# A change to a kernel

A Trainium2 kernel in raw Bass. Each change is traced through the code before it is run; then its result is given, and at the end why.

## The inputs

From the reference program:

~~~python
kernel_name = 'mk_seq_postln_d1_jaxref_r8_f984d6'
_drawn_inputs = setup_inputs
def setup_inputs(seed: int=0):
    np.random.seed(seed)
    _w = jnp.asarray
    def _L0_attn_setup():
        import jax, jax.numpy as jnp
        import numpy as np
        B, T, C = (2, 256, 128)
        NH = 16
        HD = C // NH
        def build_alibi_bias(n_head, max_len):
            slopes = jnp.arange(1, n_head + 1, dtype=jnp.float32) / n_head
            ar = jnp.arange(max_len, dtype=jnp.float32)
            return slopes[:, None, None] * (ar[None, None, :] - ar[None, :, None])
        key = jax.random.key(seed)
        ks = jax.random.split(key, 7)
        s = 0.02
        return {'x': jax.random.normal(ks[0], (B, T, C), dtype=jnp.float32), 'q_w': jax.random.normal(ks[1], (C, C), dtype=jnp.float32) * s, 'q_b': jnp.zeros((C,), dtype=jnp.float32), 'kv_w': jax.random.normal(ks[2], (C, 2 * C), dtype=jnp.float32) * s, 'kv_b': jnp.zeros((2 * C,), dtype=jnp.float32), 'o_w': jax.random.normal(ks[3], (C, C), dtype=jnp.float32) * s, 'o_b': jnp.zeros((C,), dtype=jnp.float32)}
    _L0_attn_in = _L0_attn_setup()
    def _L0_ffn_setup():
        import jax, jax.numpy as jnp
        import numpy as np
        TOP_K = 2
        def _ffn(x, gw, uw, dw):
            return jax.nn.silu(x @ gw.T) * (x @ uw.T) @ dw.T
        key = jax.random.key(seed)
        ks = jax.random.split(key, 8)
        w = lambda k, shape: jax.random.normal(k, shape, jnp.float32) * 0.02
        return dict(x=jax.random.normal(ks[0], (4, 256, 128), jnp.float32), gate_w=w(ks[1], (8, 128)), expert_gate=w(ks[2], (8, 352, 128)), expert_up=w(ks[3], (8, 352, 128)), expert_down=w(ks[4], (8, 128, 352)), shared_gate=w(ks[5], (352, 128)), shared_up=w(ks[6], (352, 128)), shared_down=w(ks[7], (128, 352)))
    _L0_ffn_in = _L0_ffn_setup()
    _d = {'L0_attn_x': _L0_attn_in['x'], 'L0_attn_q_w': _L0_attn_in['q_w'], 'L0_attn_q_b': _L0_attn_in['q_b'], 'L0_attn_kv_w': _L0_attn_in['kv_w'], 'L0_attn_kv_b': _L0_attn_in['kv_b'], 'L0_attn_o_w': _L0_attn_in['o_w'], 'L0_attn_o_b': _L0_attn_in['o_b'], 'L0_ffn_gate_w': _L0_ffn_in['gate_w'], 'L0_ffn_expert_gate': _L0_ffn_in['expert_gate'], 'L0_ffn_expert_up': _L0_ffn_in['expert_up'], 'L0_ffn_expert_down': _L0_ffn_in['expert_down'], 'L0_ffn_shared_gate': _L0_ffn_in['shared_gate'], 'L0_ffn_shared_up': _L0_ffn_in['shared_up'], 'L0_ffn_shared_down': _L0_ffn_in['shared_down']}
    _x0 = _d['L0_attn_x']
    _d['L0_attn_x'] = jax.random.normal(jax.random.fold_in(jax.random.key(seed), 1), (16, 512, 128), dtype=_x0.dtype)
    del _x0
    return _d
def setup_inputs(seed=0):
    import zlib
    import numpy as np
    out = dict(_drawn_inputs(seed))
    spreads = {'L0_attn_q_b': (0.0, 0.8), 'L0_attn_kv_b': (0.0, 0.351), 'L0_attn_o_b': (0.0, 0.1)}
    factors = {'L0_attn_q_w': 8.0,
     'L0_ffn_gate_w': 8.0,
     'L0_ffn_expert_gate': 8.0,
     'L0_ffn_expert_up': 8.0,
     'L0_ffn_expert_down': 8.0,
     'L0_ffn_shared_gate': 5.908,
     'L0_ffn_shared_up': 5.853,
     'L0_ffn_shared_down': 5.877}
    for name, (base, spread) in spreads.items():
        noise = np.random.default_rng([zlib.crc32(name.encode()), seed]).standard_normal(out[name].shape)
        drawn = base * np.exp(spread * noise) if base else spread * noise
        out[name] = jnp.asarray(drawn.astype(out[name].dtype))
    for name, factor in factors.items():
        out[name] = (out[name] * factor).astype(out[name].dtype)
    return out
~~~

## The kernel

This version passes the check below. Parts that the changes do not touch are left out, as marked.

~~~python
from contextlib import ExitStack
import concourse.bass as bass
import numpy as np
# ... lines 4 to 9 stand in the diff
ACT = mybir.ActivationFunctionType
AX = mybir.AxisListType
P = 128
B, T, C = 16, 512, 128
NH, HD = 16, 8
QT = T // P
NTILE = B * QT
QUAD = 4
NQUAD = NH // QUAD
UNITS = 10
SB, MB = 2, 4
SEQ_UNITS = NQUAD * UNITS
MAXB = 40
PARTS = 3
PROD = PARTS * PARTS * HD
# ... lines 25 to 28 left out
VW = 32
SCALE = 1.0 / float(np.sqrt(HD))
NEG = -1.0e38
# ... lines 32 to 57 left out
class Step:
    def __init__(self, number, parity, every):
        self.number, self.parity, self.every = number, parity, every
    def has(self, off):
        return self.every or 0 <= self.number + off < B
    def first(self, off):
        return not self.every and self.number + off == 0
# ... lines 65 to 80 left out
def plan(g):
# ... lines 82 to 84 left out
    keyed = []
    for rank, items in enumerate((score, jobs, maxes)):
        lead = 0.5 if rank < 2 else 0.05
        keyed += [((n + lead) / len(items), rank, n, x) for n, x in enumerate(items)]
    if g == 3:
        early = {"m": 0.08, "mr": 0.25}
        keyed = [(early.get(x, a), r, n, x) for a, r, n, x in keyed]
    return [x for *_, x in sorted(keyed)]
READERS = {
# ... lines 94 to 109 left out
NE = 8
F = 352
FCH = [(j, min(P, F - j)) for j in range(0, F, P)]
NCH = len(FCH)
TURN = 4
CHUNKS = 2
CT = NTILE // CHUNKS
GROUPS = CHUNKS * NE
CSLOT = -(-(2 * CT + NE - 1) // TURN) * TURN
NSLOT = CHUNKS * CSLOT
def attention(nc, io, dram, keep):
    with ExitStack() as ctx:
        def sb(name, shape, dt=F32):
            return ctx.enter_context(nc.sbuf_tensor(name, shape, dt))
# ... lines 124 to 127 left out
        ident = sb("ident", [P, P])
# ... lines 129 to 142 left out
        xT = [sb(f"xT{n}", [P, T]) for n in range(2)]
        qstack = [sb(f"qstack{n}", [P, NH, T], BF16) for n in range(2)]
        kstack = [sb(f"kstack{n}", [P, NH, T], BF16) for n in range(2)]
# ... lines 146 to 168 left out
        x1_tiles = sb("x1_tiles", [P, QT, C])
        x1T = ynT
        scores = [ps(f"scores{n}") for n in range(SB)]
# ... lines 172 to 178 stand in the diff
        S = {n: sem(n) for n in names}
        n_const = [0]
        x_loaded = [S["x_loaded0"], S["x_loaded1"]]
        stack_loaded = [[sem(f"stack{n}_loaded{g}") for g in range(NQUAD)] for n in range(2)]
        def ready(eng, st, job):
            before = bank_before(st, job)
            if before:
                name, per, done = READERS[before[0]]
                eng.wait_ge(S[name], st.at(before[1], per, done))
# ... lines 188 to 195 left out
        with nc.Block() as block:
            @block.sync
            def _(sp):
                sp.wait_ge(S["zeros_set"], 1)
                def const(out, in_):
                    sp.dma_start(out, in_).then_inc(S["const_loaded"], 16)
                    n_const[0] += 16
# ... lines 203 to 207 left out
                const(wo[:], io["o_w"])
                const(vb[:], io["kv_b"][C:2 * C].unsqueeze(0).to_broadcast([P, C]))
                const(ob[:], io["o_b"].unsqueeze(0).to_broadcast([P, C]))
                with nc.allow_non_contiguous_dma(reason="biases by (width, head), and the router's weights transposed"):
# ... lines 212 to 220 stand in the diff
                    to_q, to_k = qstack[st.par(2)], kstack[st.par(2)]
                    rows = PARTS * HD
                    for a in range(PARTS):
                        sp.dma_start(to_q[a * rows:(a + 1) * rows, heads, :],
                                     src[0, a, :, heads, :].unsqueeze(0).to_broadcast([PARTS, HD, QUAD, T])
                                     .rearrange("c d h t -> c d (h t)")).then_inc(stack_loaded[st.par(2)][g], 16)
                    sp.dma_start(to_k[0:PROD, heads, :],
                                 src[1, :, :, heads, :].rearrange("a d h t -> (a d) (h t)").unsqueeze(0)
                                 .to_broadcast([PARTS, rows, QUAD * T])).then_inc(stack_loaded[st.par(2)][g], 16)
                def body(st):
                    if st.has(3):
                        if not st.first(3) and (st.every or st.number + 3 >= 2):
                            sp.wait_ge(S["xT_ps"], st.at(1, 1, 1))
                        sp.dma_start(xin[st.par(3)][:], io["x"][bass.ds(st.number + 3, 1)]
                                     .rearrange("b (i p) c -> p (b i) c", p=P)).then_inc(x_loaded[st.par(3)], 16)
                    if st.has(-1):
                        if not st.first(-1):
                            sp.wait_ge(S["z_ready"], st.at(-2, 1, 1))
                        sp.dma_start(xres[:], io["x"][bass.ds(st.number - 1, 1)]
                                     .rearrange("b (i p) c -> p (b i) c", p=P)).then_inc(S["xres_loaded"], 16)
                    if st.has(2):
                        sp.wait_ge(S["qk_low"], st.at(2, 2, 2))
# ... lines 243 to 268 left out
            def _(pe):
                pe.wait_ge(S["const_loaded"], n_const[0])
                pe.wait_ge(S["const_ready"], 9)
                def transposes(srcs, done):
                    for n, src in enumerate(srcs):
                        last = pe.transpose(misc[0:src.shape[1], n * P:(n + 1) * P], src, ident[:])
                    last.then_inc(S[done], 1)
                def job(st, name):
# ... lines 277 to 284 left out
                    elif name == "v":
                        for i in range(QT):
                            last = pe.matmul(misc[:, i * P:(i + 1) * P], xT[st.par(1)][:, i * P:(i + 1) * P],
# ... lines 288 to 301 left out
                    elif name == "o":
                        pe.wait_ge(S["ynT_ready"], st.at(-1, 1, 1))
                        for i in range(QT):
                            last = pe.matmul(misc[:, i * P:(i + 1) * P], ynT[:, i * P:(i + 1) * P], wo[:],
                                             start=True, stop=True)
                        last.then_inc(S["o_ps"], 1)
# ... lines 308 to 310 left out
                    elif name == "lg":
                        pe.wait_ge(S["x1T_ready"], st.at(-1, 1, 1))
                        for i in range(QT):
                            last = pe.matmul(misc[:, i * 8:(i + 1) * 8], x1T[:, i * P:(i + 1) * P], gw[:],
                                             start=True, stop=True)
                        last.then_inc(S["lg_ps"], 1)
# ... lines 317 to 322 stand in the diff
                            pe.wait_ge(stack_loaded[st.par(off)][head // QUAD], st.at_same(off, 64))
                    if n >= MB or not st.first(off):
                        pe.wait_ge(S["max_taken"], st.at(off, MAXB, n - MB + 1))
                    bank = maxed[n % MB]
# ... lines 327 to 333 left out
                    for h, i, col in blocks:
                        pe.matmul(bank[:, col:col + (i + 1) * P], q[0:MAX_ROW, h, i * P:(i + 1) * P],
                                  ks[0:MAX_ROW, h, 0:(i + 1) * P], start=True, stop=False)
                        last = pe.matmul(bank[:, col + i * P:col + (i + 1) * P], identb[:], causal[:],
                                         start=False, stop=True)
                    last.then_inc(S["max_ready"], 1)
                def unit(st, g, u):
# ... lines 341 to 345 left out
                    for hh in range(QUAD):
                        for kt in range(QT):
                            at, col, width = segment(hh, kt)
                            if at == u:
                                h = g * QUAD + hh
                                last = pe.matmul(scores[n % SB][:, col:col + width],
# ... lines 352 to 354 left out
                def weighted(st, off, g, k):
# ... lines 356 to 362 left out
                    for hh in range(QUAD):
                        at, col, width = segment(hh, kt)
                        last = pe.matmul(pv[hh * VW:(hh + 1) * VW, kt * P:T], vaug[st.par(off)][:, kt, g * QUAD + hh, :],
# ... lines 366 to 383 left out
            def _(act):
                def copy(out, in_, done, scale=1.0):
                    act.activation(out, in_, ACT.Copy, scale=scale).then_inc(S[done], 1)
                def job(st, name):
# ... lines 388 to 410 left out
                    elif name == "yn":
                        act.wait_ge(S["ynT_ps"], st.at(-1, 1, 1))
# ... lines 413 to 416 left out
                def body(st):
                    for g in range(NQUAD):
                        off, pg = (0, g - 1) if g else (-1, NQUAD - 1)
                        for item in plan(g):
                            if item.startswith("unit") and st.has(0):
                                u = int(item[4:])
                                act.wait_ge(S["unit_ready"], st.at(0, SEQ_UNITS, UNITS * g + u + 1))
                                if u == 0 and (g >= 2 or not st.first(0)):
                                    act.wait_ge(S["pv_ready"], st.at(0, 4, g - 1))
                                act.activation(probs[g % 2][:, u * T:(u + 1) * T],
                                               scores[(UNITS * g + u) % SB][:], ACT.Exp).then_inc(S["exp_done"], 1)
                            elif item == "pv3" and st.has(off):
                                act.wait_ge(S["pv_ready"], st.at(off, 4, pg + 1))
                                if st.every or st.number + off >= 2:
                                    act.wait_ge(S["y_ps"], st.at(off - 2, 4, 4))
# ... lines 432 to 437 stand in the diff
            def _(pool):
                pool.memset(zeros[:], 0.0).then_inc(S["zeros_set"], 1)
                pool.wait_ge(S["const_loaded"], n_const[0])
                pool.memset(minus_half[:], -0.5).then_inc(S["const_ready"], 1)
                pool.memset(eps[:], EPS).then_inc(S["const_ready"], 1)
                def body(st):
                    for g in range(NQUAD):
                        for item in plan(g):
# ... lines 446 to 454 left out
                            elif item in ("qr", "kr") and st.has(2):
                                w = "qk".index(item[0])
                                pool.wait_ge(S["qk_high"], st.at(2, 4, w + 3))
                                pool.tensor_tensor(parts[:, w, 2, :], rest[w][:], parts[:, w, 1, :],
                                                   ALU.subtract).then_inc(S["qk_low"], 1)
# ... lines 460 to 468 left out
                                pool.tensor_copy(keep["x1"][:, bass.ds((st.number - 1) * QT, QT), :],
                                                 x1_tiles[:]).then_inc(S["x1_kept"], 1)
# ... lines 471 to 477 left out
            def _(dve):
# ... lines 479 to 483 left out
                dve.tensor_scalar(qb_scaled[:], qb[:], SCALE, None, ALU.mult).then_inc(S["const_ready"], 1)
# ... lines 485 to 490 left out
                def job(st, name):
# ... lines 492 to 508 left out
                    elif name == "v":
# ... lines 510 to 512 left out
                        for i in range(QT):
                            ins = dve.tensor_tensor(
# ... lines 515 to 564 left out
                        dve.tensor_copy(keep["logits"][:, bass.ds((st.number - 1) * QT, QT), :],
                                        misc[:, 0:QT * 8].rearrange("p (i e) -> p i e", e=8)).then_inc(S["logits_kept"], 1)
# ... lines 567 to 594 left out
def routing_constants():
    before = bf16_bits(np.triu(np.ones((P, P), np.float32), 1))
    rank = np.arange(NE, 0, -1, dtype=np.float32)
    slot_row = np.repeat(np.arange(NSLOT, dtype=np.float32) % CSLOT * P, NE - 1).reshape(NSLOT, NE - 1)
# ... lines 599 to 604 left out
        self.kind, self.first, self.count, self.base = kind, first, count, base
# ... lines 606 to 617 left out
class TileStep:
    def __init__(self, seg, number, like):
        self.seg, self.number, self.like = seg, number, like
    def has(self, off):
        return 0 <= self.like + off < self.seg.count
    def ring(self, off, depth):
        return (self.like + off) % depth
# ... lines 625 to 630 left out
    def tile(self, off):
        return self.number + off + self.seg.base
# ... lines 633 to 648 left out
def experts(nc, io, dram, keep):
    with ExitStack() as ctx:
        def sb(name, shape, dt=F32):
            return ctx.enter_context(nc.sbuf_tensor("e_" + name, shape, dt))
        def ps(name):
# ... lines 654 to 673 stand in the diff
        ratio = sb("ratio", [P, NTILE])
        norm = sb("norm", [P, NTILE])
        prob = [sb("prob_best", [P, NTILE]), sb("prob_second", [P, NTILE])]
        weight = [sb("weight_best", [P, NTILE]), sb("weight_second", [P, NTILE])]
        counts = sb("counts", [P, GROUPS, CT])
        running = sb("running", [P, GROUPS, CT])
# ... lines 680 to 683 left out
        padded = sb("padded", [P, GROUPS])
        ends = sb("ends", [P, GROUPS])
        shift = sb("shift", [P, GROUPS])
# ... lines 687 to 705 stand in the diff
        minus_half = sb("minus_half", [P, 1])
        rstd = sb("rstd", [P, TURN])
        gate_ps = [ps(f"gate_ps{n}") for n in range(2)]
        up_ps = [ps(f"up_ps{n}") for n in range(2)]
# ... lines 710 to 723 stand in the diff
        with nc.Block() as block:
            @block.vector
            def _(dve):
                done = [0]
                def link(ins, name=None):
                    done[0] += 1
                    ins.then_inc(S["routed"], 1)
                    dve.wait_ge(S["routed"], done[0])
                    if name:
                        at_routed[name] = done[0]
                dve.memset(onesb[:], 1.0).then_inc(S["const_set"], 1)
# ... lines 735 to 741 stand in the diff
                for n, src in ((0, logits), (1, others)):
# ... lines 743 to 755 stand in the diff
                link(dve.tensor_tensor_scan(running[:].rearrange("p g t -> p (g t)"), ones_f[:],
                                            counts[:].rearrange("p g t -> p (g t)"), 0.0, ALU.mult, ALU.add))
                link(dve.tensor_tensor(start[:], running[:, :, 0], counts[:, :, 0], ALU.subtract))
                link(dve.tensor_tensor(group_n[:], running[:, :, CT - 1], start[:], ALU.subtract))
# ... lines 760 to 771 left out
                link(dve.tensor_tensor(running[:], running[:], shift[:].unsqueeze(2).to_broadcast([P, GROUPS, CT]), ALU.add))
                for c in range(CHUNKS):
                    tiles = slice(c * CT, (c + 1) * CT)
                    link(dve.tensor_tensor(place[:, tiles, :],
# ... lines 776 to 784 stand in the diff
                        k = st.ring(0, 2)
# ... lines 786 to 791 stand in the diff
                        dve.tensor_tensor(total[:, bass.ds(at, 1), :], y_ps[:, 0:C].unsqueeze(1),
                                          x1[:, bass.ds(at, 1), :], ALU.add).then_inc(S["y_taken"], 1)
                    if st.mixes(0):
# ... lines 795 to 799 left out
                        last = 4 * tile
                        for n in range(2):
                            if n:
                                dve.wait_ge(S["mix_step"], last + 1)
                            dve.scalar_tensor_tensor(mixed[:, slot:slot + 1, :], picked[:, slot, n:n + 1, :],
                                                     weight[n][:, bass.ds(tile, 1)],
                                                     mixed[:, slot:slot + 1, :] if n else total[:, bass.ds(tile, 1), :],
                                                     ALU.mult, ALU.add).then_inc(S["mix_step"], 1)
                        dve.wait_ge(S["mix_step"], last + 2)
                        dve.bn_stats(stats[:, slot, :], mixed[:, slot, :]).then_inc(S["mix_step"], 1)
                        dve.wait_ge(S["mix_step"], last + 3)
                        dve.sem_inc(S["stats_passed"], 1)
                        dve.bn_aggr(mean_var[:, slot, :], stats[:, slot, :]).then_inc(S["mix_step"], 1)
                        dve.wait_ge(S["mix_step"], last + 4)
                        dve.tensor_scalar(var_eps[:, slot:slot + 1], mean_var[:, slot, 1:2], EPS, None,
                                          ALU.add).then_inc(S["stats_ready"], 1)
                    if st.mixes(NORM_LAG):
                        slot, c = st.token_ring(NORM_LAG, TURN), st.token(NORM_LAG)
                        n = c + seg.mix_chunk * CT
                        dve.wait_ge(S["rstd_ready"], n + 1)
                        if st.like - seg.mix_at - NORM_LAG >= TURN or seg.mix_chunk:
                            dve.wait_ge(out_stored[slot], (n - slot) * (16 // TURN))
# ... lines 822 to 833 stand in the diff
                link(dve.reciprocal(prob[0][:], norm[:]))
                link(dve.tensor_tensor(prob[1][:], ratio[:], prob[0][:], ALU.mult))
                link(dve.tensor_tensor(norm[:], prob[0][:], prob[1][:], ALU.add))
                link(dve.tensor_scalar(norm[:], norm[:], 1e-20, None, ALU.add))
                link(dve.reciprocal(norm[:], norm[:]))
                for n in range(2):
                    link(dve.tensor_tensor(weight[n][:], prob[n][:], norm[:], ALU.mult))
# ... lines 841 to 854 stand in the diff
                    if st.has(3):
                        if seg.kind == ROUTED and st.like == -3:
                            sp.wait_ge(S[f"x_scattered{chunk}"], 32 * CT)
                        slot, n = st.ring(3, TURN), st.number + 3
                        if seg.base or st.like + 3 >= TURN:
                            sp.wait_ge(S["x_ready"], st.tile(3) + 1 - TURN)
                        src = x1[:, bass.ds(n + seg.first, 1), :] if seg.kind == SHARED else \
                            dram["x_sorted"][chunk][bass.ds(n * P, P), :].unsqueeze(1)
                        sp.dma_start(xs[:, slot:slot + 1, :], src).then_inc(xs_loaded[slot], 16)
                    if seg.kind == ROUTED and st.has(-2):
                        slot, n = st.ring(-2, TURN), st.number - 2
                        sp.wait_ge(S["y_taken"], st.tile(-2) + 1)
                        sp.dma_start(dram["y_sorted"][chunk][bass.ds(n * P, P), :], ys[:, slot, :]).then_inc(y_stored[chunk][slot], 16)
                    if st.mixes(NORM_LAG):
                        slot, n = st.token_ring(NORM_LAG, TURN), st.token(NORM_LAG) + seg.mix_chunk * CT
                        sp.wait_ge(S["result_ready"], n + 1)
                        sp.dma_start(dram["out"][bass.ds(n * P, P), :], result[:, slot, :]).then_inc(out_stored[slot], 16)
                run_segments(sp, body, SEGMENTS)
                for slot in range(TURN):
                    sp.wait_ge(out_stored[slot], 16 * NTILE // TURN)
            @block.tensor
            def _(pe):
                pe.wait_ge(S["const_loaded"], CONSTS)
                banks = [0]
                def transpose_weights(e):
# ... lines 880 to 886 stand in the diff
                                last = pe.transpose(bank[:, f0:f0 + fw], raw_in[w][0:fw, e, j, :], ident[0:fw, 0:fw])
                            else:
# ... lines 889 to 902 stand in the diff
                    pe.reg_load(expert_of[st.ring(off, TURN)],
                                expert_i[0:1, bass.ds(st.number + off + st.seg.first, 1)])
                def expert(st, off):
                    if st.seg.kind == SHARED:
                        return slice(NE, NE + 1)
                    return bass.ds(pe.snap(expert_of[st.ring(off, TURN)], min_val=0, max_val=NE - 1), 1)
                def body(st):
# ... lines 910 to 920 stand in the diff
                        slot = st.ring(1, TURN)
                        pe.wait_ge(xs_loaded[slot], (st.tile(1) - slot) * (16 // TURN) + 16)
                        pe.transpose(x_ps[:, 0:P], xs[:, slot, :], ident[:]).then_inc(S["x_ready"], 1)
                    if st.has(-1):
                        k = st.ring(-1, 2)
                        pe.wait_ge(S["hid_done"], st.tile(-1) + 1)
                        if seg.base or st.like >= 2:
                            pe.wait_ge(S["hT_kept"], st.tile(-1))
                        for j in range(NCH):
                            last = pe.transpose(h_ps[:, j * P:(j + 1) * P], hid[k][:, j * P:(j + 1) * P], ident[:])
                        last.then_inc(S["h_ready"], 1)
                    if st.has(-2):
                        k, e = st.ring(-2, 2), expert(st, -2)
                        if not st.has(-1):
                            pe.wait_ge(S["hT_kept"], st.tile(-2) + 1)
                        if seg.base or st.like >= 3:
                            pe.wait_ge(S["y_taken"], st.tile(-2))
                        for j, (f0, fw) in enumerate(FCH):
                            last = pe.matmul(y_ps[:, 0:C], hT[k][0:fw, j * P:(j + 1) * P],
                                             w_down[0:fw, e, j, :].rearrange("p a c -> p (a c)"),
                                             start=j == 0, stop=j == NCH - 1)
                        last.then_inc(S["y_ready"], 1)
                run_segments(pe, body, first_tiles)
                pe.wait_ge(S["experts_loaded"], EXPERT_RAWS)
# ... lines 945 to 954 stand in the diff
                                      .rearrange("e p c -> p e c")).then_inc(S["experts_loaded"], 16)
                for e in range(0, NE, NE // 2):
                    act.dma_start(raw_down[:, e:e + NE // 2, :], io["expert_down"][e:e + NE // 2]
                                  .rearrange("e c f -> c e f")).then_inc(S["experts_loaded"], 16)
                banks = [0]
                def keep_weights(e):
                    for w in range(3):
# ... lines 962 to 968 stand in the diff
                            rows = FCH[-1][1]
                            last = act.activation(w_down[0:rows, e, NCH - 1, :],
                                                  bank[0:rows, (NCH - 1) * C:NCH * C], ACT.Copy)
# ... lines 972 to 980 stand in the diff
                        act.wait_ge(S["gate_ready"], st.tile(0) + 1)
# ... lines 982 to 991 stand in the diff
                        if st.like - 2 >= TURN:
                            act.wait_ge(y_stored[chunk][slot], (st.number - 2 - slot) * (16 // TURN))
                        elif chunk:
# ... lines 995 to 1000 stand in the diff
            @block.gpsimd
            def _(pool):
                pool.memset(minus_half[:], -0.5).then_inc(S["half_set"], 1)
                pool.wait_ge(S["half_set"], 1)
                pool.wait_ge(S["routed"], at_routed["placed"])
                for c in range(CHUNKS):
                    for t in range(c * CT, (c + 1) * CT):
                        for n in range(2):
                            pool.indirect_dma_start(out=dram["x_sorted"][c],
                                                    out_offset=bass.IndirectOffsetOnAxis(ap=place_i[n][:, t:t + 1], axis=0),
                                                    in_=x1[:, t, :], in_offset=None).then_inc(S[f"x_scattered{c}"], 16)
# ... lines 1012 to 1032 left out
def constants():
    q, k = stack_constants()
    before, rank, slot_row = routing_constants()
    eye = np.eye(P, dtype=np.float32)
    return {"ident": eye, "identb": bf16_bits(eye), "causal": causal_constant(), "qstack_rows": q,
            "kstack_rows": k, "before": before, "rank": rank, "slot_row": slot_row}
def build(nc, io):
    dram = {"out": io["out"],
# ... lines 1041 to 1048 stand in the diff
    import concourse.bacc as bacc
    from concourse.bass_utils import run_bass_kernel_spmd
    nc = bacc.Bacc("TRN2", target_bir_lowering=False, num_devices=1)
    arrays = {n: np.ascontiguousarray(inputs[source]) for n, source in _INPUTS.items()} | constants()
    io = {n: nc.dram_tensor("in_" + n, a.shape, mybir.dt.from_np(a.dtype), kind="ExternalInput").ap()
          for n, a in arrays.items()}
    io["out"] = nc.dram_tensor("out", (B * T, C), F32, kind="ExternalOutput").ap()
# ... lines 1056 to 1058 left out
~~~

## The check

Each version is built for the chip and then run in the instruction-level simulator with its race detector on. The run must end, and the outputs must be finite and agree with the reference within bounds. A version can fail by a data race, a semaphore race, a deadlock, NaN or inf, wrong values, a read of memory that it has not written, or a refusal by the build. The simulator fills memory that was never written with NaN and refuses most reads of bytes that still belong to an earlier tile.

## Change 1, to the kernel above

~~~diff
--- before.py
+++ after.py
@@ -4,6 +4,7 @@
 from concourse import mybir
 F32 = mybir.dt.float32
 BF16 = mybir.dt.bfloat16
+F32R = mybir.dt.float32r
 I32 = mybir.dt.int32
 U16 = mybir.dt.uint16
 ALU = mybir.AluOpType
@@ -172,7 +173,7 @@
         maxed = [ps(f"maxed{n}") for n in range(MB)]
         pv = ps("pv")
         misc = ps("misc")
-        names = """const_loaded const_ready unit_ready max_ready pv_ready xT_ps q_ps k_ps v_ps m_ps y_ps ynT_ps o_ps
+        names = """const_loaded stack_rows_loaded const_ready unit_ready max_ready pv_ready xT_ps q_ps k_ps v_ps m_ps y_ps ynT_ps o_ps
             x1T_ps lg_ps exp_done xT_ready qk_high y_kept m_high ynT_ready x1T_ready max_taken rowmax_ready
             qk_split m_rest v_ready y_normed z_ready ln_done rstd_ready logits_kept zeros_set rows_zeroed masked qk_low res_biased x1_kept x_loaded0 x_loaded1 stats_passed maxima_passed exp_passed
             xres_loaded parts_stored max_rows""".split()
@@ -212,9 +213,7 @@
                     const(qb[:], io["q_b"].rearrange("(h d u) -> d h u", d=HD, u=1))
                     const(kb[:], io["kv_b"][0:C].rearrange("(h d u) -> d h u", d=HD, u=1))
                     const(gw[:], io["gate_w"].rearrange("e c -> c e"))
-                for n in range(2):
-                    const(qstack[n][PROD:, :, :].bitcast(U16), io["qstack_rows"])
-                    const(kstack[n][PROD:, :, :].bitcast(U16), io["kstack_rows"])
+                const(keep["rank"][:], io["rank"].unsqueeze(0).to_broadcast([P, NE]))
                 def load_stack(st, g):
                     src = dram["parts"][st.par(2)]
                     heads = slice(g * QUAD, (g + 1) * QUAD)
@@ -317,6 +316,8 @@
                 def max_bank(st, n):
                     pair, k = divmod(n, 5)
                     off = max_stage(n)
+                    if n == 0 and st.first(off):
+                        pe.wait_ge(S["stack_rows_loaded"], 64)
                     if k in (0, 2, 4):
                         head = 2 * pair + (k == 2) + (k == 4)
                         if k != 2 or head % QUAD == 0:
@@ -432,6 +433,9 @@
                                 copy(yraw[st.par(off)][:, pg, :], pv[:], "y_kept")
                             elif item in STAGE and st.has(STAGE[item]):
                                 job(st, item)
+                for n in range(2):
+                    act.dma_start(qstack[n][PROD:, :, :].bitcast(U16), io["qstack_rows"]).then_inc(S["stack_rows_loaded"], 16)
+                    act.dma_start(kstack[n][PROD:, :, :].bitcast(U16), io["kstack_rows"]).then_inc(S["stack_rows_loaded"], 16)
                 act.wait_ge(S["const_ready"], 9)
                 steps(act, body)
             @block.gpsimd
@@ -654,20 +658,20 @@
             return ctx.enter_context(nc.psum_tensor("e_" + name, [P, T], F32))
         def sem(name):
             return ctx.enter_context(nc.semaphore("e_" + name))
-        x1, logits = keep["x1"], keep["logits"]
+        x1, logits, rank = keep["x1"], keep["logits"], keep["rank"]
         ident = sb("ident", [P, P])
         before = sb("before", [P, P], BF16)
         onesb = sb("onesb", [P, P], BF16)
-        rank = sb("rank", [P, NE])
         slot_row = sb("slot_row", [1, NSLOT, NE - 1])
         raw_in = [sb("raw_gate", [P, NE + 1, NCH, C]), sb("raw_up", [P, NE + 1, NCH, C])]
         raw_down = sb("raw_down", [P, NE + 1, F])
-        w_in = sb("w_in", [P, NE + 1, 2, F])
+        w_in = sb("w_in", [P, NE + 1, 2, 2, F], F32R)
         w_down = sb("w_down", [P, NE + 1, NCH, C])
         top = [sb("best", [P, NTILE]), sb("second", [P, NTILE])]
         keyed = sb("keyed", [P, NTILE, NE])
         top_key = sb("top_key", [P, NTILE])
-        one = [sb("one_best", [P, NTILE, NE]), sb("one_second", [P, NTILE, NE])]
+        one_both = sb("one_both", [P, 2 * NTILE * NE])
+        one = [one_both[:, n * NTILE * NE:(n + 1) * NTILE * NE].rearrange("p (t e) -> p t e", e=NE) for n in range(2)]
         others = sb("others", [P, NTILE, NE])
         chosen = sb("chosen", [P, NTILE, NE], BF16)
         expo = sb("expo", [P, NTILE, NE])
@@ -687,19 +691,20 @@
         place = sb("place", [P, NTILE, NE])
         place_f = sb("place_f", [P, NTILE])
         place_i = [sb("place_best", [P, NTILE], I32), sb("place_second", [P, NTILE], I32)]
-        past = sb("past", [1, NSLOT, NE - 1])
+        past = one_both[0:1, 0:NSLOT * (NE - 1)].rearrange("p (s e) -> p s e", e=NE - 1)
         expert_f = sb("expert_f", [1, NSLOT])
         expert_i = sb("expert_i", [1, NSLOT], I32)
         total = sb("total", [P, NTILE, C])
         xs = sb("xs", [P, TURN, C])
-        xT = [sb(f"xT{n}", [P, P]) for n in range(2)]
+        xT = [sb(f"xT{n}", [P, 2, P], F32R) for n in range(2)]
         gate = [sb(f"gate{n}", [P, F]) for n in range(2)]
         hid = [sb(f"hid{n}", [P, NCH * P]) for n in range(2)]
-        hT = [sb(f"hT{n}", [P, NCH * P]) for n in range(2)]
-        ys = sb("ys", [P, TURN, C])
-        picked = sb("picked", [P, TURN, 2, C])
-        mixed = sb("mixed", [P, TURN, C])
-        result = sb("result", [P, TURN, C])
+        hT = [t[:].rearrange("p g t -> p (g t)")[:, 0:NCH * P] for t in (counts, running)]
+        after_raw = raw_down[:].rearrange("p e f -> p (e f)")[:, 0:5 * TURN * C].rearrange("p (n c) -> p n c", c=C)
+        ys = after_raw[:, 0:TURN]
+        picked = after_raw[:, TURN:3 * TURN].rearrange("p (s n) c -> p s n c", n=2)
+        mixed = after_raw[:, 3 * TURN:4 * TURN]
+        result = after_raw[:, 4 * TURN:5 * TURN]
         stats = sb("stats", [P, TURN, 6])
         mean_var = sb("mean_var", [P, TURN, 2])
         var_eps = sb("var_eps", [P, TURN])
@@ -710,14 +715,14 @@
         x_ps, h_ps, y_ps, spare_ps = ps("x_ps"), ps("h_ps"), ps("y_ps"), ps("spare_ps")
         prep_ps = [gate_ps[0], up_ps[0], gate_ps[1], up_ps[1]]
         names = """const_loaded shared_loaded experts_loaded const_set weight_ps weight_kept routed prefix_ps exponents
-            x_scattered0 x_scattered1 x_ready xT_kept gate_ready up_ready silu_done hid_done h_ready hT_kept
+            x_scattered0 x_scattered1 weight_rest x_ready xT_kept xT_rest gate_ready up_ready silu_done hid_done h_ready hT_kept
             y_ready y_taken half_set stats_passed mix_step stats_ready rstd_ready result_ready""".split()
         S = {n: sem(n) for n in names}
         xs_loaded = [sem(f"xs_loaded{n}") for n in range(TURN)]
         y_stored = [[sem(f"y{c}_stored{n}") for n in range(TURN)] for c in range(CHUNKS)]
         picked_in = [sem(f"picked_in{n}") for n in range(TURN)]
         out_stored = [sem(f"out_stored{n}") for n in range(TURN)]
-        CONSTS, SHARED_RAWS, EXPERT_RAWS = 16 * 4, 16 * (2 * NCH + 1), 16 * (2 * NCH + 2)
+        CONSTS, SHARED_RAWS, EXPERT_RAWS = 16 * 3, 16 * (2 * NCH + 1), 16 * (2 * NCH + 2)
         first_tiles, later_tiles = SEGMENTS[:1], SEGMENTS[1:]
         at_routed = {}
         STORED = 16 * (CSLOT // TURN)
@@ -735,7 +740,6 @@
                 dve.memset(ones_f[:], 1.0).then_inc(S["const_set"], 1)
                 for n in range(2):
                     dve.memset(hid[n][:, F:], 0.0).then_inc(S["const_set"], 1)
-                dve.wait_ge(S["const_loaded"], CONSTS)
                 dve.wait_ge(S["const_set"], 4)
                 by_expert = [P, NTILE, NE]
                 link(dve.tensor_reduce(top[0][:], logits[:], AX.X, ALU.max))
@@ -743,13 +747,11 @@
                     link(dve.tensor_tensor(keyed[:], src[:], top[n][:].unsqueeze(2).to_broadcast(by_expert), ALU.is_equal))
                     link(dve.tensor_tensor(keyed[:], keyed[:], rank[:].unsqueeze(1).to_broadcast(by_expert), ALU.mult))
                     link(dve.tensor_reduce(top_key[:], keyed[:], AX.X, ALU.max))
-                    link(dve.tensor_tensor(one[n][:], keyed[:], top_key[:].unsqueeze(2).to_broadcast(by_expert), ALU.is_equal))
+                    link(dve.tensor_tensor(one[n], keyed[:], top_key[:].unsqueeze(2).to_broadcast(by_expert), ALU.is_equal))
                     if n == 0:
-                        link(dve.scalar_tensor_tensor(others[:], one[0][:], NEG, logits[:], ALU.mult, ALU.add))
+                        link(dve.scalar_tensor_tensor(others[:], one[0], NEG, logits[:], ALU.mult, ALU.add))
                         link(dve.tensor_reduce(top[1][:], others[:], AX.X, ALU.max))
-                link(dve.tensor_tensor(chosen[:], one[0][:], one[1][:], ALU.add), "chosen")
-                link(dve.tensor_tensor(expo[:], logits[:], top[0][:].unsqueeze(2).to_broadcast(by_expert), ALU.subtract))
-                link(dve.tensor_tensor(ratio[:], top[1][:], top[0][:], ALU.subtract), "exponents")
+                link(dve.tensor_tensor(chosen[:], one[0], one[1], ALU.add), "chosen")
                 dve.wait_ge(S["prefix_ps"], 2)
                 link(dve.tensor_copy(counts[:].rearrange("p (k e) t -> p k e t", k=CHUNKS),
                                      x_ps[:].rearrange("p (k t e) -> p k e t", k=CHUNKS, e=NE)), "counted")
@@ -776,9 +778,18 @@
                                            spare_ps[:, c * CT * NE:(c + 1) * CT * NE].rearrange("p (t e) -> p t e", e=NE),
                                            running[:, c * NE:(c + 1) * NE, :].rearrange("p e t -> p t e"), ALU.add))
                 for n in range(2):
-                    link(dve.tensor_tensor(keyed[:], one[n][:], place[:], ALU.mult))
+                    link(dve.tensor_tensor(keyed[:], one[n], place[:], ALU.mult))
                     link(dve.tensor_reduce(place_f[:], keyed[:], AX.X, ALU.add))
                     link(dve.tensor_copy(place_i[n][:], place_f[:]), "placed")
+                banks = [0]
+                def keep_rests(e):
+                    for w in range(2):
+                        bank = prep_ps[(banks[0] + w) % len(prep_ps)]
+                        dve.wait_ge(S["weight_kept"], banks[0] + w + 1)
+                        dve.tensor_tensor(w_in[:, e, w, 1, :], bank[:, 0:F], w_in[:, e, w, 0, :].bitcast(F32),
+                                          ALU.subtract).then_inc(S["weight_rest"], 1)
+                    banks[0] += 3
+                keep_rests(NE)
                 def body(st):
                     seg = st.seg
                     if st.has(0):
@@ -786,6 +797,11 @@
                         dve.wait_ge(S["silu_done"], st.tile(0) + 1)
                         dve.wait_ge(S["up_ready"], st.tile(0) + 1)
                         dve.tensor_tensor(hid[k][:, 0:F], gate[k][:], up_ps[k][:, 0:F], ALU.mult).then_inc(S["hid_done"], 1)
+                    if st.has(1):
+                        k = st.ring(1, 2)
+                        dve.wait_ge(S["xT_kept"], st.tile(1) + 1)
+                        dve.tensor_tensor(xT[k][:, 1, :], x_ps[:, 0:P], xT[k][:, 0, :].bitcast(F32),
+                                          ALU.subtract).then_inc(S["xT_rest"], 1)
                     if seg.kind == SHARED and st.has(-2):
                         at = st.number - 2 + seg.first
                         dve.wait_ge(S["y_ready"], st.tile(-2) + 1)
@@ -822,12 +838,17 @@
                         dve.tensor_scalar(result[:, slot, :], mixed[:, slot, :], mean_var[:, slot, 0:1],
                                           rstd[:, slot:slot + 1], ALU.subtract, ALU.mult).then_inc(S["result_ready"], 1)
                 run_segments(dve, body, first_tiles)
+                for e in range(NE):
+                    keep_rests(e)
+                link(dve.tensor_tensor(expo[:], logits[:], top[0][:].unsqueeze(2).to_broadcast(by_expert), ALU.subtract))
+                link(dve.tensor_tensor(ratio[:], top[1][:], top[0][:], ALU.subtract), "exponents")
+                dve.wait_ge(S["const_loaded"], CONSTS)
                 for c in range(CHUNKS):
                     s = slice(c * CSLOT, (c + 1) * CSLOT)
                     link(dve.tensor_tensor(past[:, s, :], slot_row[:, s, :],
                                            ends[0:1, c * NE:(c + 1) * NE - 1].unsqueeze(1).to_broadcast([1, CSLOT, NE - 1]),
                                            ALU.is_ge))
-                link(dve.tensor_reduce(expert_f[:], past[:], AX.X, ALU.add))
+                link(dve.tensor_reduce(expert_f[:], past, AX.X, ALU.add))
                 link(dve.tensor_copy(expert_i[:], expert_f[:]), "experts")
                 dve.wait_ge(S["exponents"], 2)
                 link(dve.tensor_reduce(norm[:], expo[:], AX.X, ALU.add))
@@ -841,14 +862,13 @@
                 run_segments(dve, body, later_tiles)
             @block.sync
             def _(sp):
-                for out, in_ in ((ident[:], io["ident"]), (before[:].bitcast(U16), io["before"]),
-                                 (rank[:], io["rank"].unsqueeze(0).to_broadcast([P, NE])),
-                                 (slot_row[:], io["slot_row"].unsqueeze(0))):
-                    sp.dma_start(out, in_).then_inc(S["const_loaded"], 16)
                 for raw, name in zip(raw_in, ("gate", "up")):
                     for j, (f0, fw) in enumerate(FCH):
                         sp.dma_start(raw[0:fw, NE, j, :], io["shared_" + name][f0:f0 + fw, :]).then_inc(S["shared_loaded"], 16)
                 sp.dma_start(raw_down[:, NE, :], io["shared_down"]).then_inc(S["shared_loaded"], 16)
+                for out, in_ in ((ident[:], io["ident"]), (before[:].bitcast(U16), io["before"]),
+                                 (slot_row[:], io["slot_row"].unsqueeze(0))):
+                    sp.dma_start(out, in_).then_inc(S["const_loaded"], 16)
                 def body(st):
                     seg = st.seg
                     chunk = seg.first // CSLOT
@@ -880,7 +900,9 @@
                     for w in range(3):
                         n = banks[0]
                         if n >= len(prep_ps):
+                            full, w_before = divmod(n - len(prep_ps), 3)
                             pe.wait_ge(S["weight_kept"], n - len(prep_ps) + 1)
+                            pe.wait_ge(S["weight_rest"], 2 * full + min(w_before + 1, 2))
                         bank = prep_ps[n % len(prep_ps)]
                         for j, (f0, fw) in enumerate(FCH):
                             if w < 2:
@@ -889,14 +911,15 @@
                                 last = pe.transpose(bank[0:fw, j * C:(j + 1) * C], raw_down[:, e, f0:f0 + fw], ident[:])
                         last.then_inc(S["weight_ps"], 1)
                         banks[0] += 1
-                pe.wait_ge(S["shared_loaded"], SHARED_RAWS)
-                transpose_weights(NE)
                 pe.wait_ge(S["const_set"], 4)
                 pe.wait_ge(S["routed"], at_routed["chosen"])
                 tokens = chosen[:].rearrange("p t e -> p (t e)")
                 pe.matmul(spare_ps[:], before[:], tokens, start=True, stop=True).then_inc(S["prefix_ps"], 1)
                 pe.matmul(x_ps[:], onesb[:], tokens, start=True, stop=True).then_inc(S["prefix_ps"], 1)
+                pe.wait_ge(S["shared_loaded"], SHARED_RAWS)
+                transpose_weights(NE)
                 pe.wait_ge(S["weight_kept"], banks[0])
+                pe.wait_ge(S["weight_rest"], banks[0] // 3 * 2)
                 pe.wait_ge(S["routed"], at_routed["counted"])
                 expert_of = [ctx.enter_context(pe.register(f"expert_of{n}")) for n in range(TURN)]
                 def load_expert(st, off):
@@ -910,11 +933,13 @@
                     seg = st.seg
                     if st.has(0):
                         k, e = st.ring(0, 2), expert(st, 0)
-                        pe.wait_ge(S["xT_kept"], st.tile(0) + 1)
-                        pe.matmul(gate_ps[k][:, 0:F], xT[k][:], w_in[:, e, 0, :].rearrange("p a f -> p (a f)"),
-                                  start=True, stop=True).then_inc(S["gate_ready"], 1)
-                        pe.matmul(up_ps[k][:, 0:F], xT[k][:], w_in[:, e, 1, :].rearrange("p a f -> p (a f)"),
-                                  start=True, stop=True).then_inc(S["up_ready"], 1)
+                        pe.wait_ge(S["xT_rest"], st.tile(0) + 1)
+                        for w, (bank, done) in enumerate(((gate_ps[k], "gate_ready"), (up_ps[k], "up_ready"))):
+                            for n, (x_part, w_part) in enumerate(((0, 0), (0, 1), (1, 0))):
+                                last = pe.matmul(bank[:, 0:F], xT[k][:, x_part, :],
+                                                 w_in[:, e, w, w_part, :].rearrange("p a f -> p (a f)"),
+                                                 start=n == 0, stop=n == 2)
+                            last.then_inc(S[done], 1)
                     if seg.kind == ROUTED and st.has(1):
                         load_expert(st, 1)
                     if st.has(1):
@@ -945,10 +970,12 @@
                 for e in range(NE):
                     transpose_weights(e)
                 pe.wait_ge(S["weight_kept"], banks[0])
+                pe.wait_ge(S["weight_rest"], banks[0] // 3 * 2)
                 pe.wait_ge(S["routed"], at_routed["experts"])
                 run_segments(pe, body, later_tiles)
             @block.scalar
             def _(act):
+                act.wait_ge(S["shared_loaded"], SHARED_RAWS)
                 for raw, name in zip(raw_in, ("gate", "up")):
                     for j, (f0, fw) in enumerate(FCH):
                         act.dma_start(raw[0:fw, 0:NE, j, :], io["expert_" + name][:, f0:f0 + fw, :]
@@ -962,7 +989,7 @@
                         act.wait_ge(S["weight_ps"], banks[0] + 1)
                         bank = prep_ps[banks[0] % len(prep_ps)]
                         if w < 2:
-                            last = act.activation(w_in[:, e, w, :], bank[:, 0:F], ACT.Copy)
+                            last = act.activation(w_in[:, e, w, 0, :], bank[:, 0:F], ACT.Copy)
                         else:
                             act.activation(w_down[:, e, 0:NCH - 1, :].rearrange("p a c -> p (a c)"),
                                            bank[:, 0:(NCH - 1) * C], ACT.Copy)
@@ -972,9 +999,6 @@
                         last.then_inc(S["weight_kept"], 1)
                         banks[0] += 1
                 keep_weights(NE)
-                act.wait_ge(S["routed"], at_routed["exponents"])
-                for t in (expo[:].rearrange("p t e -> p (t e)"), ratio[:]):
-                    act.activation(t, t, ACT.Exp).then_inc(S["exponents"], 1)
                 def body(st):
                     if st.has(0):
                         k = st.ring(0, 2)
@@ -982,10 +1006,10 @@
                         act.activation(gate[k][:], gate_ps[k][:, 0:F], ACT.Silu).then_inc(S["silu_done"], 1)
                     if st.has(1):
                         act.wait_ge(S["x_ready"], st.tile(1) + 1)
-                        act.activation(xT[st.ring(1, 2)][:], x_ps[:, 0:P], ACT.Copy).then_inc(S["xT_kept"], 1)
+                        act.activation(xT[st.ring(1, 2)][:, 0, :], x_ps[:, 0:P], ACT.Copy).then_inc(S["xT_kept"], 1)
                     if st.has(-1):
                         act.wait_ge(S["h_ready"], st.tile(-1) + 1)
-                        act.activation(hT[st.ring(-1, 2)][:], h_ps[:, 0:NCH * P], ACT.Copy).then_inc(S["hT_kept"], 1)
+                        act.activation(hT[st.ring(-1, 2)], h_ps[:, 0:NCH * P], ACT.Copy).then_inc(S["hT_kept"], 1)
                     if st.seg.kind == ROUTED and st.has(-2):
                         chunk, slot = st.seg.first // CSLOT, st.ring(-2, TURN)
                         act.wait_ge(S["y_ready"], st.tile(-2) + 1)
@@ -995,6 +1019,9 @@
                             act.wait_ge(y_stored[chunk - 1][slot], STORED)
                         act.activation(ys[:, slot, :], y_ps[:, 0:C], ACT.Copy).then_inc(S["y_taken"], 1)
                 run_segments(act, body, first_tiles)
+                act.wait_ge(S["routed"], at_routed["exponents"])
+                for t in (expo[:].rearrange("p t e -> p (t e)"), ratio[:]):
+                    act.activation(t, t, ACT.Exp).then_inc(S["exponents"], 1)
                 for e in range(NE):
                     keep_weights(e)
                 run_segments(act, body, later_tiles)
@@ -1041,8 +1068,9 @@
             "parts": [nc.dram_tensor(f"parts{n}", (2, PARTS, HD, NH, T), BF16).ap() for n in range(2)],
             "x_sorted": [nc.dram_tensor(f"x_sorted{c}", (CSLOT * P, C), F32).ap() for c in range(CHUNKS)],
             "y_sorted": [nc.dram_tensor(f"y_sorted{c}", (CSLOT * P, C), F32).ap() for c in range(CHUNKS)]}
-    with nc.sbuf_tensor("x1_all", [P, NTILE, C], F32) as x1, nc.sbuf_tensor("logits", [P, NTILE, NE], F32) as logits:
-        keep = {"x1": x1, "logits": logits}
+    with nc.sbuf_tensor("x1_all", [P, NTILE, C], F32) as x1, nc.sbuf_tensor("logits", [P, NTILE, NE], F32) as logits, \
+            nc.sbuf_tensor("rank", [P, NE], F32) as rank:
+        keep = {"x1": x1, "logits": logits, "rank": rank}
         attention(nc, io, dram, keep)
         experts(nc, io, dram, keep)
 def kernel(**inputs):
~~~

### Trace

1. Hunks in order.
 - `F32R` alias added.
 - Attention: semaphore `stack_rows_loaded` added; the fixed stack-row loads move from the sync queue to the scalar queue; `rank` is loaded into `keep["rank"]`; `max_bank` waits for 64.
 - Experts buffers: `w_in` and `xT` get a second part in F32R; `one_both` holds `one` and later `past`; `hT` lies over `counts`/`running`; `ys`, `picked`, `mixed`, `result` lie over `raw_down`.
 - New semaphores `weight_rest`, `xT_rest`; `CONSTS` becomes 48.
 - Vector: early `const_loaded` wait removed; `expo`/`ratio` links moved; `keep_rests` added; `xT_rest` in the body.
 - Sync: shared weights before constants.
 - Tensor: extra waits, prefix matmuls first, three matmuls per product.
 - Scalar: waits `shared_loaded` first; the Exp pair moves after the first tiles; `hT`, `xT` writes re-addressed.
 - `build`: `rank` allocated outside.

2. Stack rows. Two trips, two DMAs each, 16 per DMA: 64, equal to `pe.wait_ge(S["stack_rows_loaded"], 64)`. The wait sits at n == 0 of the first sequence's maxima. Only the full total is awaited, so four DMAs sharing the semaphore do no harm. The other printed loads of the stacks go to `[0:PROD]`, disjoint rows. Any unit of that sequence needs maxima that the same tensor queue issued after the wait, as far as the printed lines show. Closed.

3. `rank`. It is written in attention by `const(keep["rank"][:], ...)`, which counts into `n_const`; the tensor queue waits for that total. Experts read it in a later Block. The removed vector wait also covered `slot_row`; a new `dve.wait_ge(S["const_loaded"], CONSTS)` stands before its only printed reads. Three DMAs give 48 = `16 * 3`. The tensor queue still begins with that wait, which covers `ident` and `before`.

4. Aliases. CT = 32, CSLOT = ceil(71/4)·4 = 72, NSLOT = 144. `past` takes 144·7 = 1008 floats of `one_both`'s 1024. It is written after "placed", on the same engine, with every link waited for. `hT` takes 384 of 512 floats of each of `counts`/`running`; the scalar write needs `h_ready`, which needs `hid_done`, which the vector queue issues after its last read of `running`. `after_raw` takes 5·4·128 = 2560 of 3168 floats; shared slice NE begins at 2816, outside. The expert slices are read by transposes before later tiles begin. These close.

5. Space. `w_in` grows 25344 B, `xT` 1024; `hT` gives back 3072, the four rings 10240, `past` 4032: about 9 KB net growth. The visible tensors sum to about 209 KB in decimal units, plus small hidden ones and `ones_f` (about 2 to 3 KB), against about 212,800 B usable. The hidden allocations prevent an exact total; it looks tight but inside.

6. F32R operands. Scalar writes part 0 as F32R, vector writes part 1 as F32R from PSUM minus part 0 bitcast to F32: one PSUM input, one SBUF input. The Trainium skill's page on PSUM allows one tensor input from PSUM to a VectorE instruction, so this is legal. Both matmul operands are F32R, and the output is 352 columns in one bank. The order start at n == 0, stop at n == 2 is one group per bank.

7. First tiles. Is `x_ps` overwritten before the vector read? The tensor queue does `pe.wait_ge(S["xT_rest"], st.tile(0) + 1)` before the next transpose in the body, so tile 1's transpose follows tile 0's rest. Vector and scalar reads of `x_ps` are ordered by `xT_kept`. The vector body waits `silu_done` for tile 0 before `xT_kept` for tile 1, and the tensor queue issues tile 0's matmuls before tile 1's transpose: no cycle.

8. Bank reuse in `transpose_weights`. n = 4: divmod(0, 3) = (0, 0), wait `weight_rest` ≥ 1, the rest of gate bank 0. n = 6: (0, 2), wait ≥ 2. n = 7: (1, 0), wait ≥ 3. These match two rests per expert. For the shared weights `weight_kept` reaches 3 and `weight_rest` 2, with no dependence on the scalar queue's later work.

9. After the first tiles, does the moved Exp agree with the moved links? Scalar order:
 `run_segments(act, body, first_tiles)`, then `act.wait_ge(S["routed"], at_routed["exponents"])`, the two Exp, then `for e in range(NE): keep_weights(e)`.
 Vector order:
 `run_segments(dve, body, first_tiles)`, then `for e in range(NE): keep_rests(e)`, and only then `link(... expo ...)` and `link(... ratio ...), "exponents")`.

10. By hand: after `keep_rests(NE)`, `banks[0]` is 3 on vector. `keep_rests(0)`, w = 0 waits `weight_kept` ≥ 3 + 0 + 1 = 4. The printed increment of `weight_kept` is in `keep_weights`, on the scalar queue; after the shared weights it stands at 3. The fourth comes from `keep_weights(0)`, which scalar reaches only past its wait on `routed`.

11. Can `routed` reach that value otherwise? `link` is the printed incrementer; each call adds 1 and waits for it. `at_routed["exponents"]` is the count at the `ratio` link, recorded while the vector block is traced, before the scalar block. At `keep_rests(0)` the count stands at "placed", two below it: `expo` and `ratio` are missing. `keep_rests` increments `weight_rest`, not `routed`. So scalar waits for vector's `ratio`, and vector waits for scalar's fourth `weight_kept`.

12. Could the tensor queue break it? It transposes expert 0 and raises `weight_ps`, but that releases only the scalar queue's `keep_weights`, which has not been reached. It then stops at n = 7, needing `weight_kept` ≥ 4. Neither queue can pass its wait, since each executes its waits in program order. The cycle does not depend on timing or data.

13. Weighing: attention, the prefix work and the shared tiles run through. Then vector and scalar block on each other on every schedule. The tight space sum is the only earlier candidate and appears to fit. The forecast is a deadlock after the shared expert's tiles.

Verdict before the run: it deadlocks (chance of passing: 3 in 100).

### Result

The version deadlocked.

~~~text
DeadlockException: Deadlock detected!
simulate(): machine quiescent with 29 timeline(s) still parked — deadlock:
  core 0 I-10747: parked on SemWait { wait: SyncWait { sync_type: semaphore, id: 160, ant_name: Some("e_weight_kept"), wait_mode: sem_ge_imm, wait_value: Some(4), wait_reg: None }, receive_overhead_ns: 12 }
  core 0 I-14060: parked on SemWait { wait: SyncWait { sync_type: semaphore, id: 161, ant_name: Some("e_routed"), wait_mode: sem_ge_imm, wait_value: Some(35), wait_reg: None }, receive_overhead_ns: 8 }
  core 0 I-15059: parked on SemWait { wait: SyncWait { sync_type: semaphore, id: 188, ant_name: Some("e_y0_stored0"), wait_mode: sem_ge_imm, wait_value: Some(288), wait_reg: None }, receive_overhead_ns: 8 }
[cut]
~~~

## Trying a fix

Steps 9 to 12 found this. `e_routed` 35 is scalar's `exponents` wait; `e_weight_kept` 4 fits both `keep_rests(0)` and tensor's n = 7. `e_y0_stored0` 288 equals `STORED`, downstream. Issuing the two links before the rests frees scalar and keeps its deferred Exp pair.

~~~diff
--- before.py
+++ after.py
@@ -839,8 +839,8 @@
                                           rstd[:, slot:slot + 1], ALU.subtract, ALU.mult).then_inc(S["result_ready"], 1)
                 run_segments(dve, body, first_tiles)
+                link(dve.tensor_tensor(expo[:], logits[:], top[0][:].unsqueeze(2).to_broadcast(by_expert), ALU.subtract))
+                link(dve.tensor_tensor(ratio[:], top[1][:], top[0][:], ALU.subtract), "exponents")
                 for e in range(NE):
                     keep_rests(e)
-                link(dve.tensor_tensor(expo[:], logits[:], top[0][:].unsqueeze(2).to_broadcast(by_expert), ALU.subtract))
-                link(dve.tensor_tensor(ratio[:], top[1][:], top[0][:], ALU.subtract), "exponents")
                 dve.wait_ge(S["const_loaded"], CONSTS)
                 for c in range(CHUNKS):
~~~

The two links need only `logits` and `top`, so `routed` reaches 35 without `weight_kept`. Scalar then runs Exp and `keep_weights(0)`, which releases vector and the tensor queue. The link order and every count stay, and no buffer grows. The remaining risk is a fault that shows only past the deadlock: the rings over `raw_down`, `past` over `one_both`, or the F32R products' accuracy. The printed waits order those aliases, so a pass is expected. Chance of passing: 87 in 100.

The patched version passed the check.

The run confirms that the moved links cure the deadlock; it passed in the simulator, and the patched version was not run on a chip. Nothing of the change is given up: the Exp pair still follows the first tiles. Moving it below scalar's `keep_weights` loop would also break the cycle. "The printed waits order those aliases" guesses at left-out lines: no printed line fills `picked`.

## Why change 1 failed

The rule comes from the code: a wait must not stand, in its queue, ahead of the increment that the partner needs before it can supply what is waited for. In the starting kernel both links came early in Vector's routing chain, ahead of its tiles, and there was no `keep_rests`. A chip would hang too, since the Trainium skill's page on debugging hangs names unsatisfiable semaphore waits as a cause.

The trace in hindsight. The forecast before the first run was right. Steps 9 to 11 decided it by setting the two queues' orders side by side, and their counts hold. Step 12's stop of the tensor queue at n = 7 also recounts, 7 - 4 + 1 = 4. Step 5 rested on left-out tensors and a guess at a tight total; the simulator ran this version, so the build found the space. Step 2 rested partly on left-out lines around `max_bank`; the patched version has the same loads and wait, and passed.

To carry over. When a change moves a wait and the increments it needs within two queues, write each queue's new order side by side and check that the two queues do not each wait for an increment that stands behind the other's wait, here `keep_rests` for `keep_weights(0)` and scalar's `exponents` wait for the `ratio` link. One such wait alone is harmless when the wait that stands ahead is met without the increment behind it: in the patched version `keep_weights` still stands behind the wait on `routed`, which reaches 35 without the fourth `weight_kept`.
